# A change to a kernel

A Trainium2 kernel in raw Bass. Each change is traced through the code before it is run; then its result is given, and at the end why.

## The inputs

From the reference program:

~~~python
kernel_name = 'mk_vit_tower_d1_tok_img768_r4_ecd18a'
~~~

The reference program's inputs, by name, type and shape:

~~~text
x: float32 [2, 32, 128, 128]
L0_tok_conv_w: float32 [128, 32, 8, 8]
L0_tok_conv_b: float32 [128]
L0_tok_ln1_g: float32 [2, 128]
L0_tok_ln1_b: float32 [2, 128]
L0_tok_qkv_w: float32 [2, 128, 1536]
L0_tok_out_w: float32 [2, 512, 128]
L0_tok_out_b: float32 [2, 128]
L0_tok_ln2_g: float32 [2, 128]
L0_tok_ln2_b: float32 [2, 128]
L0_tok_ff1_w: float32 [2, 128, 512]
L0_tok_ff1_b: float32 [2, 512]
L0_tok_ff2_w: float32 [2, 512, 128]
L0_tok_ff2_b: float32 [2, 128]
L0_tok_lnf_g: float32 [128]
L0_tok_lnf_b: float32 [128]
L0_tok_head_w: float32 [128, 192]
L0_tok_head_b: float32 [192]
L0_attn_W_qkv: float32 [192, 576]
L0_attn_W_out: float32 [192, 192]
L0_attn_b_out: float32 [192]
L0_ffn_w_fc: float32 [768, 192]
L0_ffn_b_fc: float32 [768]
L0_ffn_w_proj: float32 [192, 768]
L0_ffn_b_proj: float32 [192]
L0_ffn_alpha_e: float32 [3]
L0_ffn_alpha_r: float32 [3]
~~~

## The kernel

This version passes the check below. Parts that the changes do not touch are left out, as marked.

~~~python
from contextlib import ExitStack
import numpy as np
import concourse.bass as bass
from concourse import mybir
F32 = mybir.dt.float32
F32R = mybir.dt.float32r
U8 = mybir.dt.uint8
ALU = mybir.AluOpType
ACT = mybir.ActivationFunctionType
AX_X = mybir.AxisListType.X
P = 128
IMAGES, LAYERS = 2, 2
CHANNELS, SIDE, PATCH = 32, 128, 8
TOKENS = (SIDE // PATCH) ** 2
TILES = TOKENS // P
# ... lines 16 to 36 left out
STEPS = IMAGES * LAYERS
# ... lines 38 to 59 left out
def build(nc, small, embed0, patches1, qkv_w, rest_w, rows, mix, fc_w, proj_w, head_w, aqkv_w, aout_w, out):
    with ExitStack() as ctx:
# ... lines 62 to 94 left out
        projw_raw = sb("projw_raw", [P, HC, E])
# ... lines 96 to 168 left out
        loaded = {n: sem(f"loaded_{n}") for n in (
            ["small", "mix", "rows", "fc", "proj", "head", "aqkv", "aout", "qkv1"]
# ... lines 171 to 175 left out
        mixing = sem("mixing")
        split_hi, split_lo = ({n: sem(f"{n}_{part}") for n in ("qkv0_q", "qkv0_k", "qkv0_v", "qkv1", "ff1_0", "ff1_1", "aqkv", "fc")}
                              for part in ("hi", "lo"))
        fc_mixed = sem("fc_mixed")
        mixed_weights = sem("mixed_weights")
        conv_done = sem("conv_done")
        x_ready = sems("x_ready")
        moments, rstd_ready, xn_ready, turned, tile0_ready, tile1_ready, norm_ready, yT_lo_ready = (
            sems(n) for n in ("moments", "rstd_ready", "xn_ready", "turned", "tile0_ready", "tile1_ready",
                              "norm_ready", "yT_lo_ready"))
# ... lines 186 to 210 left out
        cw3_done, cw3_ready, qz3_turned, qzT3_ready, out3_done, fc_done, hid3_ready, proj_done = (
            sem(n) for n in ("cw3_done", "cw3_ready", "qz3_turned", "qzT3_ready", "out3_done", "fc_done",
                             "hid3_ready", "proj_done"))
        def LN1(l):
            return 2 * l
        def LN2(l):
            return 2 * l + 1
        LNF, LN3, LN4 = 2 * LAYERS, 2 * LAYERS + 1, 2 * LAYERS + 2
        TURNED = {LNF: 3 * LAYERS + 1, LN3: 3 * LAYERS + 3, LN4: 3 * LAYERS + 5}
        TURNED.update({LN1(l): 3 * l + 2 for l in range(LAYERS)})
        TURNED.update({LN2(l): 3 * l + 3 for l in range(LAYERS)})
        LOW = {LN3: 2 * LAYERS + 1, LN4: 2 * LAYERS + 2}
        LOW.update({n: n + 1 for n in range(2 * LAYERS)})
# ... lines 224 to 230 left out
        def _(sp):
# ... lines 232 to 251 left out
            sp.dma_start(qkvw[1][:], qkv_w[1]).then_inc(loaded["qkv1"], 16)
# ... lines 253 to 266 left out
        def _(pe):
# ... lines 268 to 296 left out
            def turn_norm1(i, l, banks):
                for t in range(TILES):
                    pe.wait_ge(xn_ready[i], XN[LN1(l)] + t + 1)
# ... lines 300 to 371 left out
            def ff1_begin(l, i):
                pe.wait_ge(split_lo[f"ff1_{l}"], 1)
# ... lines 374 to 379 left out
            def ff1_end(l, i):
                pe.wait_ge(yT_lo_ready[i], LOW[LN2(l)])
# ... lines 382 to 425 left out
            def wait_norm3_low(i, n):
                pe.wait_ge(yT_lo_ready[i], LOW[n])
            def qk3(i):
                pe.wait_ge(split_lo["aqkv"], EPC)
# ... lines 430 to 463 left out
                mm.then_inc(qz3_turned, 1)
            def attend3(i):
                pe.wait_ge(cw3_ready, i + 1)
                pe.wait_ge(qzT3_ready, i + 1)
                for t in range(TILES):
                    for c in range(ECH):
                        mm = nc.tensor.matmul(VB[1][:, t * E:(t + 1) * E], qzT3[i][:, c, t * P:(t + 1) * P],
                                              cw3[i][:, c, :], start=(c == 0), stop=(c == ECH - 1))
                mm.then_inc(out3_done, 1)
            def fc3_part(i, hc, which):
                return product3(FB[i][hc // 2][:, (hc % 2) * TOKENS:(hc % 2 + 1) * TOKENS], i, which, slice(0, TOKENS),
                                fcw_parts, slice(hc * P, (hc + 1) * P), True)
            def fc3_chunk(i, hc):
                fc3_part(i, hc, "high")
                return fc3_part(i, hc, "low")
            def proj3(i, c, tiles=range(TILES)):
                pe.wait_ge(hid3_ready, HC * i + c + 1)
                for t in tiles:
                    mm = nc.tensor.matmul(QB[t][:, 0:E], hid3[i][:, c, t * P:(t + 1) * P],
                                          projw[:, c, :], start=(c == 0), stop=(c == HC - 1))
                    if c == HC - 1:
                        mm.then_inc(proj_done, 1)
            def values(l, i, t, which):
                if which == "high" and l == 0:
                    pe.wait_ge(split_hi["qkv0_v"], 1)
                elif l == 0:
                    pe.wait_ge(split_lo["qkv0_v"], 1)
                return v_part(l, i, t, which)
            warm_up(CB)
            conv(0)
            conv(1, 0, 6)
            pe.wait_ge(loaded["small"], 16)
            turn_norm1(0, 0, VB)
            conv(1, 6, 9)
            pe.wait_ge(tile0_ready[0], 1)
            pe.wait_ge(tile1_ready[0], 1)
            pe.wait_ge(split_hi["qkv0_k"], 1)
            k_part(0, 0, 2, "high")
            k_part(0, 0, 0, "high")
            conv(1, 9, 10, (1,))
            pe.wait_ge(split_lo["qkv0_k"], 1)
            k_part(0, 0, 2, "weight_low")
            k_part(0, 0, 0, "weight_low")
            pe.wait_ge(yT_lo_ready[0], LOW[LN1(0)])
            k_part(0, 0, 2, "low")
            k_chunk(0, 0, 3).then_inc(k_done[0], 1)
            k_part(0, 0, 0, "low")
            k_chunk(0, 0, 1).then_inc(k_done[0], 1)
            pe.wait_ge(split_hi["qkv0_q"], 1)
            q_part(0, 0, 0, "high")
            values(0, 0, 1, "high")
            pe.wait_ge(split_lo["qkv0_q"], 1)
            q_part(0, 0, 0, "weight_low")
            q_part(0, 0, 0, "low").then_inc(q_done[0], 1)
            q_part(0, 0, 1, "high")
            q_part(0, 0, 1, "weight_low")
            q_part(0, 0, 1, "low").then_inc(q_done[0], 1)
            v_part(0, 0, 0, "high")
            conv(1, 10, 11, (1,))
            values(0, 0, 0, "weight_low")
            conv(1, 9, 10, (0,))
            v_part(0, 0, 0, "low").then_inc(v_done[0], 1)
            conv(1, 10, 11, (0,))
            turn_k(0, 0, 0)
            turn_k(0, 0, 1)
            v_part(0, 0, 1, "weight_low")
            v_part(0, 0, 1, "low").then_inc(v_done[0], 1)
            conv(1, 11, 13)
            for t in range(TILES):
                context(0, 0, t)
            for t in range(TILES):
                conv(1, 13, KCONV, (t,))
            turn_q(0, 0, 0)
            pe.wait_ge(x_ready[1], TILES)
            context_out(0, 0)
            turn_q(0, 0, 1)
            attend(0, 0, 0)
            turn_norm1(1, 0, HALVES)
            attend(0, 0, 1)
            for s in range(1, STEPS):
# ... lines 544 to 555 stand in the diff
                k_part(l, i, 2, "low")
                k_chunk(l, i, 3).then_inc(k_done[i], 1)
                k_part(l, i, 0, "low")
                k_part(l, i, 1, "high")
                k_part(l, i, 1, "weight_low")
# ... lines 561 to 566 stand in the diff
                q_part(l, i, 1, "weight_low")
                v_part(l, i, 0, "high")
                q_part(l, i, 1, "low").then_inc(q_done[i], 1)
                v_part(l, i, 0, "weight_low")
                turn_norm(ip, LN2(lp), SB_)
                v_part(l, i, 0, "low").then_inc(v_done[i], 1)
                v_part(l, i, 1, "weight_low")
                turn_k(l, i, 0)
                ff1_begin(lp, ip)
                turn_k(l, i, 1)
                v_part(l, i, 1, "low").then_inc(v_done[i], 1)
                ff1_end(lp, ip)
                for t in range(TILES):
                    context(l, i, t)
                ff2(lp, ip, FF2)
                turn_q(l, i, 0)
                context_out(l, i)
                turn_q(l, i, 1)
                attend(l, i, 0)
                if s < STEPS - 1:
                    turn_norm1(1 - i, (s + 1) // 2, HALVES)
                    attend(l, i, 1)
            attend(1, 1, 1)
            turn_norm(0, LNF, CB)
            offset_through_head()
            head(0)
            turn_norm(1, LN2(1), QB[0])
            ff1_begin(1, 1)
            ff1_end(1, 1)
            turn_norm3(0, LN3, T3)
            ff2(1, 1, FF2_LAST)
            pe.wait_ge(split_lo["aqkv"], EPC)
            pe.wait_ge(end_zeroed, 2)
            wait_norm3(0, LN3)
            qk3_part(0, 0, "high")
            qk3_part(0, 1, "high")
            wait_norm3_low(0, LN3)
            qk3_part(0, 0, "low").then_inc(qk3_done, 1)
            pe.wait_ge(x_new[1], TILES * LAYERS)
            v3_part(0, 0, "high")
            qk3_part(0, 1, "low").then_inc(qk3_done, 1)
            turn_norm(1, LNF, CB)
            v3_part(0, 0, "low").then_inc(v3_done, 1)
            v3_part(0, 1, "high")
            head(1)
            v3_part(0, 1, "low").then_inc(v3_done, 1)
            k3_over_tokens(0)
            context3(0)
            context_out3(0)
            turn_q3(0)
            turn_norm3(1, LN3, T3)
            attend3(0)
            wait_norm3(1, LN3)
            wait_norm3_low(1, LN3)
            for t in range(TILES):
                qk3_part(1, t, "high")
                qk3_part(1, t, "low").then_inc(qk3_done, 1)
            v3_part(1, 0, "high")
            v3_part(1, 0, "low").then_inc(v3_done, 1)
            pe.wait_ge(h2_ready[0], 1)
            v3_part(1, 1, "high")
            turn_norm3(0, LN4, T4)
            v3_part(1, 1, "low").then_inc(v3_done, 1)
            k3_over_tokens(1)
            context3(1)
            pe.wait_ge(split_lo["fc"], EPC)
            wait_norm3(0, LN4)
            wait_norm3_low(0, LN4)
            fc3_chunk(0, 2)
            fc3_chunk(0, 0)
            fc3_part(0, 1, "high")
            context_out3(1)
            fc3_part(0, 3, "high")
            turn_q3(1)
            fc3_part(0, 1, "low").then_inc(fc_done, 1)
            fc3_part(0, 3, "low").then_inc(fc_done, 1)
            fc3_chunk(0, 4)
            attend3(1)
            pe.wait_ge(mixed_weights, 1)
            proj3(0, 0)
# ... lines 647 to 671 left out
        def _(dve):
            def add_moments(i, n, src, t, width, ready, count):
                dve.wait_ge(ready, count)
                if n in (LN1(0), LN3):
# ... lines 676 to 685 left out
            def norm_apply(i, n, src, width):
                dve.wait_ge(rstd_ready[i], n + 1)
                for t in range(TILES):
                    nc.vector.tensor_scalar(xn[i][:, t, 0:width], src[:, t, 0:width], mv[i][:, t, 0:1],
                                            rstd[i][:, t:t + 1], ALU.subtract, ALU.mult).then_inc(xn_ready[i], 1)
# ... lines 691 to 700 left out
            def norm1_tile0(i, l, bankof):
                g, b = col("ln1_g", l), col("ln1_b", l)
                dve.wait_ge(turned[i], TURNED[LN1(l)] - 1)
                nc.vector.tensor_scalar(yT_hi[i][:, 0:P], bankof[:, 0:P], g, b, ALU.mult, ALU.add).then_inc(tile0_ready[i], 1)
                nc.vector.tensor_scalar(yT[i][:, 0:P], bankof[:, 0:P], g, b, ALU.mult, ALU.add).then_inc(tile0_ready[i], 1)
            def norm1_low(i, l):
                dve.wait_ge(tile0_ready[i], 2 * l + 2)
                dve.wait_ge(tile1_ready[i], 2 * l + 2)
                nc.vector.tensor_tensor(yT_lo[i][:], yT[i][:], yT_hi[i][:].bitcast(F32),
                                        ALU.subtract).then_inc(yT_lo_ready[i], 1)
            def norm2_low(i, l):
                dve.wait_ge(norm_ready[i], 2 * l + 2)
                nc.vector.tensor_tensor(yT_lo[i][:], yT[i][:], yT_hi[i][:].bitcast(F32),
                                        ALU.subtract).then_inc(yT_lo_ready[i], 1)
# ... lines 715 to 718 left out
            def norm3_low(i, n, c, bankof):
# ... lines 720 to 722 left out
                else:
                    nc.vector.tensor_tensor(yT3_end[i][REST:P, :], bankof[0:REST, 0:TOKENS],
                                            yT3_end[i][0:REST, :].bitcast(F32), ALU.subtract).then_inc(yT_lo_ready[i], 1)
            def weight_low_part(name, n, raw, hi, lo):
                dve.wait_ge(split_hi[name], n)
                nc.vector.tensor_tensor(lo, raw, hi.bitcast(F32), ALU.subtract).then_inc(split_lo[name], 1)
# ... lines 729 to 732 left out
            def mix_alpha():
# ... lines 734 to 736 left out
                nc.vector.tensor_tensor(alpha[:].rearrange("p (i j) -> p i j", i=len(EMBED)),
                                        e.unsqueeze(2).to_broadcast(shape), r.unsqueeze(1).to_broadcast(shape),
                                        ALU.mult).then_inc(mixing, 1)
            def mix_masks():
                dve.wait_ge(mixing, 1)
                dve.wait_ge(loaded["mix"], 16)
                nc.vector.tensor_tensor(weighted[:], mix_sb[:], alpha[:].unsqueeze(1).to_broadcast([P, NMIX, MIX]),
                                        ALU.mult).then_inc(mixing, 1)
            def mix_sum():
                dve.wait_ge(mixing, 2)
                nc.vector.tensor_reduce(coef[:], weighted[:], AX_X, ALU.add).then_inc(mixing, 1)
# ... lines 748 to 772 left out
            def v_to_sbuf(l, i, t):
                dve.wait_ge(v_done[i], TILES * l + t + 1)
                nc.vector.tensor_scalar(vtok[i][:, t, :], VB[t][:], DH ** -0.5, None, ALU.mult).then_inc(vtok_odd_ready[i], 1)
# ... lines 776 to 786 left out
            def context_scaled(l, i, c):
                dve.wait_ge(cw_done[i], l + 1)
                dve.wait_ge(rksum_ready[i], l + 1)
                nc.vector.tensor_scalar(cw[i][:, c, :], WB[c % 2][:, (c // 2) * D:(c // 2 + 1) * D], rksum[i][:, c:c + 1],
                                        None, ALU.mult).then_inc(cw1_ready[i], 1)
# ... lines 792 to 801 left out
            def h_from_head(i, t):
# ... lines 803 to 805 left out
                nc.vector.scalar_tensor_tensor(out=h[i][:, t, :], in0=HB[i][:, t * E:(t + 1) * E], scalar=rstd[i][:, t:t + 1],
                                               in1=headb[:], op0=ALU.mult, op1=ALU.add).then_inc(h_ready[i], 1)
# ... lines 808 to 815 left out
            def q3_times_k_sum(i):
                dve.wait_ge(ksum3_done, i + 1)
                nc.vector.scalar_tensor_tensor(out=qks3[i], in0=KB[1][:, 0:E].unsqueeze(1).to_broadcast([P, TILES, E]),
                                               scalar=1.0, in1=qk3[i][:, :, 0:E], op0=ALU.add,
                                               op1=ALU.mult).then_inc(z3_chain, 1)
# ... lines 821 to 831 left out
            def z3_apply(i):
                dve.wait_ge(z3_chain, 4 * i + 4)
                nc.vector.tensor_tensor(qz3[i].rearrange("p t (h d) -> p t h d", d=D3), qk3_q(i),
                                        z3[i][:].unsqueeze(3).to_broadcast([P, TILES, H3, D3]), ALU.mult).then_inc(qz3_ready, 1)
            def qk3_q(i):
                return qk3[i][:, :, 0:E].rearrange("p t (h d) -> p t h d", d=D3)
            def kv3_masked(i):
                dve.wait_ge(kv3_done, i + 1)
                nc.vector.tensor_tensor(kv3[i][:], KB[0][0:EC, 0:ECH * EC].rearrange("p (c e) -> p c e", c=ECH),
                                        headmask.unsqueeze(1).to_broadcast([EC, ECH, EC]),
                                        ALU.mult).then_inc(kv3_ready, 1)
# ... lines 843 to 871 left out
            norm_stats(0, LN1(0), x[0], D, x_ready[0], 1, 1)
            norm_apply(0, LN1(0), x[0], D)
# ... lines 874 to 877 left out
            for s in range(STEPS):
# ... lines 879 to 882 left out
                if s:
                    norm_apply(ip, LN2(lp), x[ip], D)
# ... lines 885 to 889 left out
                if s:
# ... lines 891 to 899 left out
                    for t in range(TILES):
                        add_ff(lp, ip, t, FF2)
                        add_moments(ip, LN1(lp + 1), x[ip], t, D, x_new[ip], TILES * lp + t + 1)
                    for t in range(TILES):
                        close_moments(ip, LN1(lp + 1), t, D, t + 1)
                else:
# ... lines 906 to 916 left out
                    norm_stats(1, LN1(0), x[1], D, x_ready[1], 1, 1)
                    mix_masks()
                context_scaled(l, i, 1)
                if s < STEPS - 1:
                    norm_apply(1 - i, LN1((s + 1) // 2), x[1 - i], D)
# ... lines 922 to 926 left out
                if s < STEPS - 1:
                    norm1_tile0(1 - i, (s + 1) // 2, SB_)
                    norm1_low(1 - i, (s + 1) // 2)
                add_moments(i, LN2(l), x[i], 0, D, x_mid[i], TILES * l + 1)
                add_attention(l, i, 1)
                close_moments(i, LN2(l), 0, D, 1)
                add_moments(i, LN2(l), x[i], 1, D, x_mid[i], TILES * l + 2)
                close_moments(i, LN2(l), 1, D, 3)
            norm_apply(1, LN2(1), x[1], D)
# ... lines 936 to 939 left out
            norm2_low(1, 1)
# ... lines 941 to 984 left out
            k3_guard(1)
            z3_from_denominator(1)
            z3_apply(1)
            q3_to_sbuf(1)
            add_attention3(1)
            norm_stats(1, LN4, h[1], E, h2_ready[1], 1, 0)
            norm_apply(1, LN4, h[1], E)
            norm3_high(1, LN4, 0, T4[0])
            for c in range(EPC):
                norm3_low(1, LN4, c, T4[c])
            add_ff3(0)
            add_ff3(1)
        @block.scalar
        def _(act):
            def load_table(func):
                nc.scalar.activation(table_in[:], minus_half[:], func).then_inc(table_loaded, 1)
            def norm1_tile1(i, l, bankof):
                g, b = col("ln1_g", l), col("ln1_b", l)
                at = slice(P, 2 * P)
                act.wait_ge(turned[i], TURNED[LN1(l)])
                nc.scalar.activation(yT_hi[i][:, at], bankof[:, at], ACT.Identity, bias=b, scale=g).then_inc(tile1_ready[i], 1)
                nc.scalar.activation(yT[i][:, at], bankof[:, at], ACT.Identity, bias=b, scale=g).then_inc(tile1_ready[i], 1)
            def norm2_high(i, l, bankof):
                act.wait_ge(turned[i], TURNED[LN2(l)])
                nc.scalar.activation(yT_hi[i][:], bankof[:, 0:TOKENS], ACT.Identity, bias=col("ln2_b", l),
                                     scale=col("ln2_g", l)).then_inc(norm_ready[i], 1)
            def norm2_full(i, l, bankof):
                act.wait_ge(turned[i], TURNED[LN2(l)])
                nc.scalar.activation(yT[i][:], bankof[:, 0:TOKENS], ACT.Identity, bias=col("ln2_b", l),
                                     scale=col("ln2_g", l)).then_inc(norm_ready[i], 1)
            def normf(i, bankof):
                act.wait_ge(turned[i], TURNED[LNF])
                nc.scalar.activation(yT[i][:], bankof[:, 0:TOKENS], ACT.Copy, scale=col("lnf_g")).then_inc(norm_ready[i], 1)
            def norm3_high(i, n, c, bankof):
                act.wait_ge(turned[i], TURNED[n] - EPC + c + 1)
                rows = (P, REST)[c]
                nc.scalar.activation((yT3_hi, yT3_end)[c][i][0:rows, :], bankof[0:rows, 0:TOKENS],
                                     ACT.Copy).then_inc(hi3_ready[c], 1)
            def q3_to_sbuf(i):
                act.wait_ge(qz3_turned, i + 1)
                nc.scalar.activation(qzT3[i][:].rearrange("p c t -> p (c t)"),
                                     QB[0][0:EC, 0:ECH * TOKENS], ACT.Copy).then_inc(qzT3_ready, 1)
            def weight_high_part(name, raw, hi):
                nc.scalar.activation(hi, raw, ACT.Copy).then_inc(split_hi[name], 1)
            def k_exp(l, i):
                for c in (2, 3, 0, 1):
                    act.wait_ge(nkmax_ready[i], 2 * l + 2 - c // 2)
                    nc.scalar.activation(kexp[i][:, c, :], KB[c // 2][:, (c % 2) * TOKENS:(c % 2 + 1) * TOKENS],
                                         ACT.Exp, bias=nkmax[i][:, c:c + 1],
                                         accum_out=ksum[i][:, c:c + 1]).then_inc(kexp_ready[i], 1)
            def q_exp(l, i, t):
                act.wait_ge(qsub_ready, TILES * step(l, i) + t + 1)
                nc.scalar.activation(q[i][:, t, :], q[i][:, t, :], ACT.Exp).then_inc(qexp_ready, 1)
            def v_to_sbuf(l, i, t):
                act.wait_ge(v_done[i], TILES * l + t + 1)
                nc.scalar.activation(vtok[i][:, t, :], VB[t][:], ACT.Copy, scale=DH ** -0.5).then_inc(vtok_even_ready[i], 1)
            def context_scaled(l, i, c):
                act.wait_ge(cw_done[i], l + 1)
                act.wait_ge(rksum_ready[i], l + 1)
                if c == 3:
                    act.wait_ge(cw1_ready[i], l + 1)
                nc.scalar.activation(cw[i][:, c, :], WB[c % 2][:, (c // 2) * D:(c // 2 + 1) * D], ACT.Copy,
                                     scale=rksum[i][:, c:c + 1]).then_inc(cw_ready[i], 1)
            def q_to_sbuf(l, i, t):
                act.wait_ge(q_turned[i], TILES * l + t + 1)
                nc.scalar.activation(qT[i][:, t, :], QB[t][:], ACT.Copy).then_inc(qT_ready[i], 1)
            def gelu(l, i):
                for c in range(FC):
                    act.wait_ge(ff1_done[i], 2 * l + c // 2 + 1)
                    src = (SB_ if c < 2 else CB)
                    nc.scalar.activation(hid[i][:, c, :], src[:, (c % 2) * TOKENS:(c % 2 + 1) * TOKENS], ACT.Gelu,
                                         bias=col("ff1_b", l * FC + c)).then_inc(hid_ready[i], 1)
            def phi3_exp(i, t):
                act.wait_ge(qk3m_ready, TILES * i + t + 1)
                nc.scalar.activation(qk3e[i][:, t, :], qk3m[i][:, t, :], ACT.Exp).then_inc(qk3e_ready, 1)
            def v3_to_sbuf(i, t):
                act.wait_ge(v3_done, TILES * i + t + 1)
                nc.scalar.activation(v3[i][:, t, :], VB[t][:, 0:E], ACT.Copy).then_inc(v3_ready, 1)
            def context3_to_sbuf(i):
                act.wait_ge(cw3_done, i + 1)
# ... lines 1065 to 1071 stand in the diff
                    nc.scalar.activation(hid3[i][:, hc, :], src[:, (hc % 2) * TOKENS:(hc % 2 + 1) * TOKENS],
                                         ACT.Gelu_apprx_tanh, bias=fcb[:, hc:hc + 1]).then_inc(hid3_ready, 1)
            def qkv1_high_part(third):
                at = slice(third * INNER, (third + 1) * INNER)
                weight_high_part("qkv1", qkvw[1][:, at], qkvw_parts[1][0][:, at])
            def fc_high_part(c):
                act.wait_ge(fc_mixed, c + 1)
                weight_high_part("fc", fcw[:, c, :], fcw_parts[0][:, c, :])
            act.wait_ge(consts_set, 2)
            load_table(ACT.Exp)
            for n in "kqv":
                act.wait_ge(loaded[f"qkv0_{n}"], 16)
                weight_high_part(f"qkv0_{n}", qkvw[0][:, THIRDS[n]], qkvw_parts[0][0][:, THIRDS[n]])
                if n == "k":
                    norm1_tile1(0, 0, VB[1])
            for s in range(STEPS):
                l, i = divmod(s, IMAGES)
                lp, ip = divmod(s - 1, IMAGES)
                k_exp(l, i)
                if s == 0:
                    act.wait_ge(loaded["rest0"], 16)
                    weight_high_part("ff1_0", ff1w_all(0), ff1w_parts[0][0][:])
                if s:
                    norm2_high(ip, lp, SB_)
                    norm2_full(ip, lp, SB_)
                if s:
                    v_to_sbuf(l, i, 0)
                    for t in range(TILES):
                        q_exp(l, i, t)
                    gelu(lp, ip)
                else:
                    q_exp(l, i, 0)
                    v_to_sbuf(l, i, 0)
                    q_exp(l, i, 1)
# ... lines 1106 to 1117 stand in the diff
                q_to_sbuf(l, i, 1)
                if s < STEPS - 1:
                    norm1_tile1(1 - i, (s + 1) // 2, CB)
                if s == 0:
                    qkv1_high_part(0)
                    qkv1_high_part(2)
                elif s < STEPS - 1:
                    load_table(ACT.Exp)
            normf(0, CB)
            norm2_high(1, 1, QB[0])
            norm2_full(1, 1, QB[0])
            gelu(1, 1)
            load_table(ACT.Exp)
# ... lines 1131 to 1142 stand in the diff
            v3_to_sbuf(1, 0)
            norm3_high(0, LN4, 1, T4[1])
            load_table(ACT.Gelu_apprx_tanh)
            context3_to_sbuf(1)
            gelu3(0)
            norm3_high(1, LN4, 1, T4[1])
            gelu3(1)
        @block.gpsimd
        def _(pool):
            def rsqrt(i, n):
                pool.wait_ge(moments[i], 2 * TILES * (n + 1))
                nc.gpsimd.tensor_tensor(rstd[i][:], mv[i][:, :, 1], minus_half[:], ALU.pow).then_inc(rstd_ready[i], 1)
            def after_norm(i, n):
                pool.wait_ge(xn_ready[i], XN[n] + TILES)
            def norm2_low(i, l):
                pool.wait_ge(norm_ready[i], 2 * l + 2)
                nc.gpsimd.tensor_tensor(yT_lo[i][:], yT[i][:], yT_hi[i][:].bitcast(F32),
                                        ALU.subtract).then_inc(yT_lo_ready[i], 1)
            def add_bias(i, name, l, ready, count):
                pool.wait_ge(loaded["rows"], 16)
                pool.wait_ge(ready, count)
                at = ROW[name] + l * D
                nc.gpsimd.tensor_tensor(xb[i][:], x[i][:], rows_sb[:, at:at + D].unsqueeze(1).to_broadcast([P, TILES, D]),
                                        ALU.add).then_inc(xb_ready[i], 1)
            def normalise_q(l, i, t):
                pool.wait_ge(rqsum_ready, TILES * step(l, i) + t + 1)
                nc.gpsimd.tensor_tensor(qn[i][:, t, :].rearrange("p (h d) -> p h d", h=HEADS),
                                        q[i][:, t, :].rearrange("p (h d) -> p h d", h=HEADS),
                                        rqsum[i][:, t, :].unsqueeze(2).to_broadcast([P, HEADS, DH]),
                                        ALU.mult).then_inc(qn_ready[i], 1)
            def add_bias3(i, row, ready, count):
                pool.wait_ge(ready, count)
                nc.gpsimd.tensor_tensor(hb[i][:], h[i][:], row.unsqueeze(1).to_broadcast([P, TILES, E]),
                                        ALU.add).then_inc(hb_ready[i], 1)
            def mix_fc_bias():
                pool.wait_ge(mixing, 3)
                b_fc = small_sb[:, P + EC + COL["b_fc"][0]:P + EC + COL["b_fc"][0] + HC]
                nc.gpsimd.tensor_tensor(fcb[:], proj_mix[:, :, ESEG], b_fc, ALU.mult).then_inc(mixing, 1)
            def mix_proj_bias():
                pool.wait_ge(mixing, 3)
                pool.wait_ge(loaded["rows"], 16)
# ... lines 1184 to 1190 stand in the diff
                view = fcw[:, c, :].rearrange("p (s n) -> p s n", n=SEG)
                nc.gpsimd.tensor_tensor(view, view, fc_mix[:, c, :].unsqueeze(2).to_broadcast([P, HSEG, SEG]),
                                        ALU.mult).then_inc(fc_mixed, 1)
            def mix_proj(c):
                pool.wait_ge(mixing, 3)
                pool.wait_ge(loaded["proj"], 16)
                view = projw[:, c, :].rearrange("p (s n) -> p s n", n=SEG)
                part = nc.gpsimd.tensor_tensor(view, view, proj_mix[:, c, 0:ESEG].unsqueeze(2).to_broadcast([P, ESEG, SEG]),
                                               ALU.mult)
                if c == HC - 1:
                    part.then_inc(mixed_weights, 1)
            def weight_low_part(name, n, raw, hi, lo):
                pool.wait_ge(split_hi[name], n)
                nc.gpsimd.tensor_tensor(lo, raw, hi.bitcast(F32), ALU.subtract).then_inc(split_lo[name], 1)
            def third(w, n):
                at = (1, 0, 2)[n] * INNER
                return w[:, at:at + INNER]
            def qkv1_low_part(n):
                weight_low_part("qkv1", n + 1, third(qkvw[1], n), third(qkvw_parts[1][0], n), third(qkvw_parts[1][1], n))
            def aqkv_low_part(c):
                rows = slice(0, (P, REST)[c])
                weight_low_part("aqkv", 1, aqkvw[rows, c, :], aqkvw_parts[0][rows, c, :], aqkvw_parts[1][rows, c, :])
            def fc_low_part(c):
                rows = slice(0, (P, REST)[c])
                weight_low_part("fc", c + 1, fcw[rows, c, :], fcw_parts[0][rows, c, :], fcw_parts[1][rows, c, :])
            b_out = rows_sb[:, ROW["b_out"]:ROW["b_out"] + E]
            pool.wait_ge(loaded["small"], 16)
            pool.wait_ge(consts_set, 2)
            rsqrt(0, LN1(0))
            after_norm(0, LN1(0))
            pool.wait_ge(yT_lo_ready[0], LOW[LN1(0)])
            for n in "qv":
                weight_low_part(f"qkv0_{n}", 1, qkvw[0][:, THIRDS[n]], qkvw_parts[0][0][:, THIRDS[n]],
                                qkvw_parts[0][1][:, THIRDS[n]])
            def next_rsqrt(i, n):
                rsqrt(i, n)
                after_norm(i, n)
            add_bias(0, "out_b", 0, x_ready[0], TILES)
            weight_low_part("ff1_0", 1, ff1w_all(0), ff1w_parts[0][0][:], ff1w_parts[0][1][:])
            for t in range(TILES):
# ... lines 1231 to 1240 stand in the diff
            normalise_q(0, 1, 0)
            add_bias(1, "out_b", 0, x_ready[1], TILES)
# ... lines 1243 to 1285 stand in the diff
def _chunks(w, rows):
    return np.ascontiguousarray(w.reshape(w.shape[0] // rows, rows, w.shape[1]).transpose(1, 0, 2))
def _ends_twice(w):
    return np.concatenate([w, w[P:]])
def kernel(**inputs):
    import concourse.bacc as bacc
    from concourse.bass_utils import run_bass_kernel_spmd
    a = {k: np.asarray(v) for k, v in inputs.items()}
    T = "L0_tok_"
    g = SIDE // PATCH
    xt = a["x"].reshape(IMAGES, CHANNELS, g, PATCH, g, PATCH).transpose(0, 1, 3, 5, 2, 4)
    xt = xt.reshape(IMAGES, KCONV * P, TOKENS)
    convT = a[T + "conv_w"].reshape(D, KCONV * P).T
    embed0 = _chunks(np.concatenate([convT, xt[0]], axis=1), P)
    patches1 = _chunks(xt[1], P)
    cols = [a[T + n] for n in ("ln1_g", "ln1_b", "ln2_g", "ln2_b")]
    cols += [a[T + "ff1_b"].reshape(LAYERS * FC, P), a[T + "lnf_g"][None], a[T + "lnf_b"][None],
             a["L0_ffn_b_fc"].reshape(HC, P)]
    headmask = np.zeros((P, EC), np.float32)
    headmask[:EC] = np.kron(np.eye(EC // D3, dtype=np.float32), np.ones((D3, D3), np.float32))
    first_row = np.concatenate([a["L0_ffn_alpha_e"], a["L0_ffn_alpha_r"], a[T + "conv_b"]])
    small = np.concatenate([np.eye(P, dtype=np.float32), headmask, np.concatenate(cols).T,
                            np.broadcast_to(first_row, (P, NALPHA + D))], axis=1)
    rows = np.concatenate([a[T + "out_b"].reshape(-1), a[T + "ff2_b"].reshape(-1), a[T + "head_b"],
                           a["L0_attn_b_out"], a["L0_ffn_b_proj"]])[None]
    qkv_w = a[T + "qkv_w"].copy()
    qkv_w[:, :, 2 * INNER:] = qkv_w[:, :, 2 * INNER:].reshape(LAYERS, D, HEADS, DH)[:, :, V_ORDER].reshape(LAYERS, D, INNER)
    out_w = a[T + "out_w"].reshape(LAYERS, HEADS, DH, D)[:, V_ORDER].reshape(LAYERS, INNER, D)
    rest = [np.concatenate([_chunks(out_w[l], P).reshape(P, -1), a[T + "ff1_w"][l],
                            _chunks(a[T + "ff2_w"][l], P).reshape(P, -1)], axis=1) for l in range(LAYERS)]
    mask_h = np.array([[u < r * e for u in range(HMAX)] for e in EMBED for r in RATIO], np.uint8).T
    mask_e = np.array([[u < e for u in range(E)] for e in EMBED for r in RATIO], np.uint8).T
    masks = np.zeros((P, NMIX, MIX), np.uint8)
    in_e = _ends_twice(mask_e).reshape(EPC, P, 1, MIX).transpose(1, 0, 2, 3)
    masks[:, FC_MIX:PROJ_MIX] = (in_e * mask_h[::SEG]).reshape(P, -1, MIX)
    in_h = mask_h.reshape(HC, P, 1, MIX).transpose(1, 0, 2, 3)
    seg_e = np.concatenate([mask_e[::SEG], np.ones((1, MIX), np.uint8)])
    masks[:, PROJ_MIX:BIAS_MIX] = (in_h * seg_e).reshape(P, -1, MIX)
    masks[:, BIAS_MIX:] = mask_e[::SEG]
    host = {
        "small": small, "embed0": embed0, "patches1": patches1,
        "qkv_w": qkv_w, "rest_w": np.stack(rest), "rows": rows,
        "mix": masks,
        "fc_w": _chunks(_ends_twice(a["L0_ffn_w_fc"].T), P), "proj_w": _chunks(a["L0_ffn_w_proj"].T, P),
        "head_w": a[T + "head_w"], "aqkv_w": _chunks(_ends_twice(a["L0_attn_W_qkv"]), P),
        "aout_w": _chunks(a["L0_attn_W_out"], EC),
    }
    host = {k: np.ascontiguousarray(v) for k, v in host.items()}
    nc = bacc.Bacc("TRN2", target_bir_lowering=False, num_devices=1)
    args = {k: nc.dram_tensor(f"in_{k}", v.shape, U8 if v.dtype == np.uint8 else F32, kind="ExternalInput").ap()
            for k, v in host.items()}
    out = nc.dram_tensor("out_tokens", (IMAGES, P, TILES, E), F32, kind="ExternalOutput").ap()
    build(nc, out=out, **args)
    r = run_bass_kernel_spmd(nc, [{f"in_{k}": v for k, v in host.items()}], core_ids=[0])
    got = r.results[0]["out_tokens"]
    return np.ascontiguousarray(got.transpose(0, 2, 1, 3)).reshape(IMAGES, TOKENS, E)
~~~

## The check

Each version is built for the chip and then run in the instruction-level simulator with its race detector on. The run must end, and the outputs must be finite and agree with the reference within bounds. A version can fail by a data race, a semaphore race, a deadlock, NaN or inf, wrong values, a read of memory that it has not written, or a refusal by the build. The simulator fills memory that was never written with NaN and refuses most reads of bytes that still belong to an earlier tile. The race detector takes semaphore waits and drains, with what follows from them, as order. Queue order serves between TensorE's matmuls and transposes, except in the row-tile case below; on another engine it does not order a compute instruction's write after an earlier compute instruction's read, whatever the distance. It also counts as data races, when nothing orders them, two engines on one PSUM bank and 32-partition quadrant, reads included; two matmuls from different row tiles of one tiling mode into one bank and quadrant; and two Pool instructions in which different Q7 cores both read or both write the same 16 partitions, the cores being counted from each operand's start partition. A wait on an engine's compute instruction covers its earlier compute instructions. Most reads of SBUF or PSUM bytes last written under another tensor's name are refused, padding included.

## Change 1, to the kernel above

~~~diff
--- before.py
+++ after.py
@@ -544,12 +544,14 @@
                 l, i = divmod(s, IMAGES)
                 lp, ip = divmod(s - 1, IMAGES)
                 if l:
-                    pe.wait_ge(split_lo["qkv1"], 3)
+                    pe.wait_ge(split_hi["qkv1"], 3)
                 pe.wait_ge(tile0_ready[i], 2 * l + 1)
                 q_part(l, i, 0, "high")
                 pe.wait_ge(tile1_ready[i], 2 * l + 1)
                 k_part(l, i, 2, "high")
                 k_part(l, i, 0, "high")
+                if l:
+                    pe.wait_ge(split_lo["qkv1"], 1)
                 k_part(l, i, 0, "weight_low")
                 k_part(l, i, 2, "weight_low")
                 pe.wait_ge(yT_lo_ready[i], LOW[LN1(l)])
@@ -561,6 +563,8 @@
                 pe.wait_ge(x_mid[ip], TILES * (lp + 1))
                 v_part(l, i, 1, "high")
                 k_part(l, i, 1, "low").then_inc(k_done[i], 1)
+                if l:
+                    pe.wait_ge(split_lo["qkv1"], 3)
                 q_part(l, i, 0, "weight_low")
                 q_part(l, i, 1, "high")
                 q_part(l, i, 0, "low").then_inc(q_done[i], 1)
@@ -1065,7 +1069,7 @@
                 nc.scalar.activation(cw3[i][:].rearrange("p c e -> p (c e)"), VB[0][0:EC, 0:ECH * E],
                                      ACT.Copy).then_inc(cw3_ready, 1)
             def gelu3(i):
-                act.wait_ge(mixing, 4)
+                act.wait_ge(mixing, 5)
                 for hc in range(HC):
                     act.wait_ge(fc_done, HC // 2 * i + hc // 2 + 1)
                     src = FB[i][hc // 2]
@@ -1106,12 +1110,13 @@
                     act.wait_ge(loaded["qkv1"], 16)
                     qkv1_high_part(1)
                 if s == 1:
-                    fc_high_part(0)
                     act.wait_ge(loaded["rest1"], 16)
                     weight_high_part("ff1_1", ff1w_all(1), ff1w_parts[1][0][:])
                 if s == 2:
                     act.wait_ge(loaded["aqkv"], 16)
                     weight_high_part("aqkv", aqkvw, aqkvw_parts[0][:])
+                if s == STEPS - 1:
+                    fc_high_part(0)
                 q_to_sbuf(l, i, 0)
                 for c in (0, 2, 3):
                     context_scaled(l, i, c)
@@ -1131,12 +1136,12 @@
             phi3_exp(0, 0)
             normf(1, CB)
             phi3_exp(0, 1)
-            fc_high_part(1)
             for t in range(TILES):
                 v3_to_sbuf(0, t)
             context3_to_sbuf(0)
             q3_to_sbuf(0)
             norm3_high(1, LN3, 1, T3[1])
+            fc_high_part(1)
             phi3_exp(1, 0)
             phi3_exp(1, 1)
             norm3_high(0, LN4, 0, T4[0])
@@ -1184,7 +1189,7 @@
                 b_proj = rows_sb[:, ROW["b_proj"]:ROW["b_proj"] + E].rearrange("p (s n) -> p s n", n=SEG)
                 nc.gpsimd.tensor_tensor(projb[:].rearrange("p (s n) -> p s n", n=SEG), b_proj,
                                         bias_mix.unsqueeze(2).to_broadcast([P, ESEG, SEG]),
-                                        ALU.mult).then_inc(mixed_weights, 1)
+                                        ALU.mult).then_inc(mixing, 1)
             def mix_fc(c):
                 pool.wait_ge(mixing, 3)
                 pool.wait_ge(loaded["fc"], 16)
@@ -1231,10 +1236,9 @@
                 normalise_q(0, 0, t)
             next_rsqrt(1, LN1(0))
             pool.wait_ge(yT_lo_ready[1], LOW[LN1(0)])
-            qkv1_low_part(0)
             next_rsqrt(0, LN2(0))
             add_bias(0, "ff2_b", 0, x_mid[0], TILES)
-            mix_fc(0)
+            qkv1_low_part(0)
             norm2_low(0, 0)
             qkv1_low_part(1)
             qkv1_low_part(2)
@@ -1243,43 +1247,44 @@
             normalise_q(0, 1, 1)
             next_rsqrt(0, LN1(1))
             pool.wait_ge(yT_lo_ready[0], LOW[LN1(1)])
+            next_rsqrt(1, LN2(0))
+            mix_fc(0)
+            norm2_low(1, 0)
             add_bias(1, "ff2_b", 0, x_mid[1], TILES)
-            next_rsqrt(1, LN2(0))
-            mix_proj(4)
             weight_low_part("ff1_1", 1, ff1w_all(1), ff1w_parts[1][0][:], ff1w_parts[1][1][:])
+            normalise_q(1, 0, 0)
             add_bias(0, "out_b", 1, x_new[0], TILES)
-            norm2_low(1, 0)
+            normalise_q(1, 0, 1)
+            next_rsqrt(1, LN1(1))
+            pool.wait_ge(yT_lo_ready[1], LOW[LN1(1)])
+            next_rsqrt(0, LN2(1))
             mix_fc(1)
-            for t in range(TILES):
-                normalise_q(1, 0, t)
-            next_rsqrt(1, LN1(1))
-            next_rsqrt(0, LN2(1))
-            mix_proj(2)
-            mix_proj(0)
-            aqkv_low_part(1)
             norm2_low(0, 1)
             add_bias(0, "ff2_b", 1, x_mid[0], TILES * LAYERS)
-            for t in range(TILES):
-                normalise_q(1, 1, t)
-            mix_fc_bias()
-            mix_proj(1)
+            aqkv_low_part(1)
+            mix_proj(4)
+            normalise_q(1, 1, 0)
+            mix_proj_bias()
+            normalise_q(1, 1, 1)
             add_bias(1, "out_b", 1, x_new[1], TILES)
             aqkv_low_part(0)
+            mix_fc_bias()
             rsqrt(0, LNF)
             next_rsqrt(1, LN2(1))
             add_bias(1, "ff2_b", 1, x_mid[1], TILES * LAYERS)
             next_rsqrt(0, LN3)
-            mix_proj(3)
+            for c in (1, 0, 3):
+                mix_proj(c)
             add_bias3(0, b_out, h_ready[0], TILES)
             rsqrt(1, LNF)
             fc_low_part(0)
             next_rsqrt(1, LN3)
             add_bias3(1, b_out, h_ready[1], TILES)
             fc_low_part(1)
-            mix_proj(5)
             next_rsqrt(0, LN4)
-            mix_proj_bias()
-            pool.wait_ge(mixed_weights, 2)
+            for c in (2, 5):
+                mix_proj(c)
+            pool.wait_ge(mixing, 5)
             add_bias3(0, projb[:], h2_ready[0], 1)
             next_rsqrt(1, LN4)
             add_bias3(1, projb[:], h2_ready[1], 1)
~~~

### Trace

1. Hunks, in the diff's order.
   - PE, `l=1`: `split_lo["qkv1"]` 3 becomes `split_hi["qkv1"]` 3. A lo 1 wait stands before the k `weight_low` parts, and a lo 3 wait before the q `weight_low`.
   - Act: `gelu3` waits `mixing` 5 instead of 4. `fc_high_part(0)` moves from s=1 to s=3. `fc_high_part(1)` moves behind `norm3_high(1, LN3, ...)`.
   - Pool: `mix_proj_bias` now increments `mixing`, not `mixed_weights`. The order changes for `qkv1_low_part(0)`, `mix_fc`, `mix_proj`, `add_bias`, `norm2_low(1, 0)`, `normalise_q`, `aqkv_low_part(1)` and both bias mixes. `yT_lo_ready[1]` gets a wait. The last wait is `mixing` 5.

2. Which third does each qkv1 count stand for? Act runs `qkv1_high_part(1)`, then `(0)`, then `(2)`, so hi 1, 2, 3 are k, q, v. Pool's `third` uses `(1, 0, 2)[n]`, so lo 1, 2, 3 are also k, q, v. At s=2 the PE waits hi 3 before `q_part(l, i, 0, "high")`, which covers all high parts. Lo 1 covers the low weights of k for `k_part(…, "weight_low")`, `k_chunk(l, i, 3)` and `k_part(l, i, 1, "weight_low")`. Between that point and the lo 3 wait stand only k parts and `v_part(l, i, 1, "high")`. Every q and v `weight_low` comes after lo 3. At s=3 the counts are already reached.

3. Did the old early lo 3 wait order anything else? Pool never touches PSUM, so it held no bank for the PE. What Pool had waited for by then belongs to the steps up to s=1. At s=1 the PE itself waits for `yT_lo_ready[0]` at `LOW[LN2(0)]` in `ff1_end`. Inputs at s=2 have their own `tile0_ready`, `tile1_ready` and `yT_lo_ready` waits. The old wait is not needed on the printed lines.

4. Counts of `mixing`: DVE gives 1 (`mix_alpha`), 2 (`mix_masks`), 3 (`mix_sum`). Pool then runs `mix_proj_bias`, which waits 3 and gives 4, and later `mix_fc_bias`, which gives 5. Could 4 or 5 be reached by other increments? Both Pool increments follow Pool's own wait on 3, so all DVE increments come first, and a wait at 5 needs all five. With the old value 4, that wait in `gelu3` would have been met by projb alone. The new 5 stands for `fcb`, which it reads. Pool's `pool.wait_ge(mixing, 5)` before `add_bias3(0, projb[:], ...)` covers projb, an earlier Pool instruction. Later `mix_proj` calls waiting at 3 find it passed with DVE's increments ordered.

5. `mixed_weights` now has one increment, from `mix_proj(HC - 1)`. The calls are 4, then 1, 0, 3, then 2, 5; the old ones were 4, 2, 0, 1, 3, 5. Each chunk is scaled once and 5 is last. `pe.wait_ge(mixed_weights, 1)` therefore covers all six chunks, since a wait on an engine's compute instruction covers its earlier compute instructions. Pool had its `mixed_weights` wait of 2 replaced. Lines 647 to 671 are left out; no printed line waits for 2.

6. Pool at s=0 and s=1: `next_rsqrt(0, LN2(0))`, `add_bias(0, "ff2_b", ...)` with `x_mid[0]` 2, `qkv1_low_part(0)`, `norm2_low(0, 0)`. Act issues all qkv1 high parts at s=0, while `norm_ready[0]` 2 comes at s=1, so no wait points forward. `LOW[LN1(1)]` = 3 for image 0 comes from DVE's `norm1_low` at the end of s=1, as before.

7. Pool at s=2: `next_rsqrt(1, LN2(0))`, `mix_fc(0)`, `norm2_low(1, 0)`, `add_bias(1, "ff2_b", 0, ...)`. Can the wait on `norm_ready[1]` 2 need something Pool still owes? Act's `norm2_full` needs `turn_norm(1, LN2(0))`, which stands in the PE before `ff1_begin(0, 1)` and before any `turn_q(1, 0, …)`. It needs xn from DVE's `norm_apply`, served by the rsqrt just issued, and `split_lo["qkv1"]` 3, already given. The ff2 bias is consumed only by `add_ff(0, 1)`, which needs `ff2` after `ff1_end`. No cycle arises.

8. `ff1_1` low parts serve the PE's `ff1_begin(1, 0)` at s=3; Act made its high part at s=1. `add_bias(0, "out_b", 1, x_new[0], 2)` between the two `normalise_q` calls needs `x_new[0]`, finished at s=1. Per image, the order of xb fills remains out_b 0, ff2_b 0, out_b 1, ff2_b 1, so the `xb_ready` counts keep their meaning. x is read after `x_mid` or `x_new`, and its next writer uses the new xb.

9. The new wait `yT_lo_ready[1]` ≥ 3: increments are DVE (LN1(0)), Pool (LN2(0)), DVE (`norm1_low(1, 1)` at s=2). The third needs `turn_norm1(1, 1, HALVES)` after `attend(1, 0, 0)`, hence qn[0] for both tiles, cw, and Act's `norm1_tile1`. Pool has already issued both `normalise_q(1, 0, t)`, `add_bias(0, "out_b", ...)` and `rsqrt(1, LN1(1))`. The wait is reachable. The next `rsqrt(0, LN2(1))` depends on DVE work after it.

10. Act lost its fc_mixed wait at s=1. Was it protecting `norm1_tile1(0, 1, CB)`, which overwrites yT[0] read by Pool's `norm2_low(0, 0)`? Old `mix_fc(0)` came before that `norm2_low`, so it could not. The closing chain is `ff1_end`'s wait on `yT_lo_ready[0]` 2, then PE `turn_norm1`, then Act's `turned` wait.

11. fcw: `mix_fc(0)` runs in Pool's s=2 part, and `fc_high_part(0)` waits `fc_mixed` 1 at s=3. `mix_fc(1)` needs `next_rsqrt(0, LN2(1))`, whose xn comes at the start of s=3. Act does not ask for it before the tail.

12. The moved `fc_high_part(1)`: Pool stops at `fc_low_part(1)` until `split_hi["fc"]` is 2. Act first needs `norm3_high(1, LN3, 1, …)`, thus the PE's `turn_norm3(1, LN3, T3)`, thus `next_rsqrt(1, LN3)`. That stands before `fc_low_part(1)`, and `fc_low_part(0)` in front of it needs only hi 1 from s=3. The PE turns before `attend3(0)`, so LN4 of image 0, whose rsqrt is behind the stop, is not involved. `q3_to_sbuf(0)` depends on `turn_q3(0)`, earlier still. The chain ends without a loop.

13. `aqkv_low_part(1)` waits hi 1 from Act's s=2, and the PE still waits `EPC` before qk3. The `mix_proj_bias` write to projb moves into s=3. The allocation of projb and the fc parts is in left-out lines, so sharing of their bytes cannot be judged. Printed names show no other user, and operands and shapes are unchanged.

14. Forecast: no fault follows from the printed lines. The riskiest new access is the read of low qkv1 weights behind staged counts, closed by `pe.wait_ge(split_lo["qkv1"], 1)` with Pool's k-first order and by the 3 before q. Next is `fcb` in `gelu3`, closed by `act.wait_ge(mixing, 5)`. What remains is hidden aliasing of projb or a hidden `mixed_weights` wait. A pass is expected.

Verdict before the run: it passes the check (chance of passing: 88 in 100).

### Result

The version passed the check. It also gave the right result on a Trainium2 chip.

## Why change 1 passed

A near version failed with a data race:

~~~text
RaceCondition: Single-core race (core 0)
READ(projw_raw) without proper synchronization with prior op WRITE(projw_raw) which is Pool instruction #59, but this READ is only synchronized with Pool instructions through #58.
Prior Instruction I-1872 :  PL TensorTensor wait:S[loaded_proj]>=16 out=[dt.float32@projw_raw_set+384:[[1152, 128], [1, 192]]] in=[dt.float32@projw_raw_set+384:[[1152, 128], [1, 192]], dt.float32@coef_set+42:[[66, 128], [1, 4], [0, 48]]] op=AluOpType.mult 
[cut]
~~~

From that version to this one:

~~~diff
--- before.py
+++ after.py
@@ -1070,5 +1070,5 @@
                                      ACT.Copy).then_inc(cw3_ready, 1)
             def gelu3(i):
-                act.wait_ge(mixing, 4)
+                act.wait_ge(mixing, 5)
                 for hc in range(HC):
                     act.wait_ge(fc_done, HC // 2 * i + hc // 2 + 1)
@@ -1190,5 +1190,5 @@
                 nc.gpsimd.tensor_tensor(projb[:].rearrange("p (s n) -> p s n", n=SEG), b_proj,
                                         bias_mix.unsqueeze(2).to_broadcast([P, ESEG, SEG]),
-                                        ALU.mult).then_inc(mixed_weights, 1)
+                                        ALU.mult).then_inc(mixing, 1)
             def mix_fc(c):
                 pool.wait_ge(mixing, 3)
@@ -1285,5 +1285,5 @@
             for c in (2, 5):
                 mix_proj(c)
-            pool.wait_ge(mixed_weights, 2)
+            pool.wait_ge(mixing, 5)
             add_bias3(0, projb[:], h2_ready[0], 1)
             next_rsqrt(1, LN4)
~~~

The easiest place to break is the PE's `pe.wait_ge(mixed_weights, 1)`, the printed wait before `proj3(0, 0)` reads `projw`. The change moves `mix_proj_bias()` up among the `normalise_q(1, 1, ...)` calls, ahead of five of the six `mix_proj` calls. Count 1 may therefore come only from `mix_proj(HC - 1)`. Sending the bias increment to `mixing` keeps that true. Chunk 5 is issued last, and a wait on it covers Pool's earlier chunks.

The near version left the bias on `mixed_weights`, so projb alone reached 1. Its message names the Pool write at `projw_raw_set+384`, which is 2 × 192, chunk 2. That chunk is issued after `next_rsqrt(0, LN4)`, and the reader was ordered only through #58, one short of #59. The reader is cut from the message; likely it is a `proj3` matmul. In the kernel before the change the bias came after `mix_proj(5)`, so count 1 already meant all chunks.

The other two differing lines keep the moved increment sound. `mixing` is now 4 after projb and 5 after `fcb`, so 5 is the count that stands for `fcb` in `gelu3`, and Pool's 5 covers projb. The deciding rule, that a count raised by one engine's compute instructions stands for whichever increment reaches it first in issue order, comes from the code; the message confirms it.

The trace in hindsight. The forecast was right. Step 5 decided it: one increment left on `mixed_weights`, from chunk 5, issued last of 4, 1, 0, 3, 2, 5. Step 4 closed the companion risk in `gelu3`. Step 14 ranked the staged `qkv1` counts as riskiest, while the near run broke at `mixed_weights`; step 5 never asked what the bias increment would have done had it stayed there. Steps 5, 13 and 14 left open a hidden wait in lines 647 to 671 and aliasing of projb; the simulator pass shows neither breaks the checked run, and the chip gave the right result.

To carry over. When a reorder moves one of several increments of a shared semaphore ahead of the others, recheck what each waited count now stands for. If the increment is moved to another semaphore, recount every wait on both.
